# A change to a kernel

A Trainium2 kernel in raw Bass. Each change is traced through the code before it is run; then its result is given, and at the end why.

## The inputs

From the reference program:

~~~python
kernel_name = 'mk_xattn_ffn_d1_seqx_r4_4e300c'
~~~

The reference program's inputs, by name, type and shape:

~~~text
x: float32 [16, 100, 512]
ctx_2048: float32 [16, 361, 512]
mask_BxS2_bf1: bool [16, 361]
L0_xattn_Wq: float32 [512, 512]
L0_xattn_Wk: float32 [512, 128]
L0_xattn_Wv: float32 [512, 128]
L0_xattn_Wo: float32 [512, 512]
L0_ffn_w_gate_up: float32 [4096, 512]
L0_ffn_w_proj: float32 [512, 2048]
~~~

## The kernel

This version passes the check below. Parts that the changes do not touch are left out, as marked.

~~~python
from contextlib import ExitStack
import concourse.bass as bass
import numpy as np
from concourse import mybir
F32 = mybir.dt.float32
F16 = mybir.dt.float16
BF16 = mybir.dt.bfloat16
U8 = mybir.dt.uint8
ALU = mybir.AluOpType
ACT = mybir.ActivationFunctionType
AX = mybir.AxisListType
P = 128
B, SQ, D = 16, 100, 512
SK = 361
G, HPG, DH = 4, 4, 32
NH = G * HPG
HID = 2048
TOK = B * SQ
KC = D // P
KT = -(-SK // P)
SKP = KT * P
NM = HID // P
CH = 512
CHUNKS = [min(CH, TOK - c * CH) for c in range(-(-TOK // CH))]
TILES = [[min(P, n - i * P) for i in range(-(-n // P))] for n in CHUNKS]
UNIT = 1024
NU_GU, NU = NM, NM + NM * D // UNIT
NC = len(CHUNKS)
NT = sum(len(t) for t in TILES)
FIRST = [sum(len(t) for t in TILES[:c]) for c in range(NC)]
SEGMENTS = [[(0, 8, 2)], [(0, 3, 18), (3, 8, None)], [(0, 8, None)], [(0, 8, None)]]
WS = 64.0
ZS = 256.0
LN_EPS = 1e-5
RMS_EPS = float(np.finfo(np.float32).eps)
PSHIFT = float(10 * np.log(2))
SCORE_SCALE = 1.0 / float(np.sqrt(DH))
SCALE_MIN = 9.9837779998779297e-09
MASK_Q, MASK_K = 2048.0, 65504.0
ROW_AUX, ROW_MAX = 96, 126
def count(per, pair, parity, extra):
    return pair * (2 * per) + (per * parity + extra)
def xattn_ffn(nc, x, ctxT, mask, wq, wk, wv, wo, w_gu, w_p, qaux, kaux, kpos, ident_h,
              block_h, ones_h, out):
    with ExitStack() as ctx:
        def sb(name, shape, dt):
            return ctx.enter_context(nc.sbuf_tensor(name, shape, dt))
        def sem(name):
            return ctx.enter_context(nc.semaphore(name))
        q_dram = nc.dram_tensor("q_dram", (2, HPG, P, TOK), F16, kind="Internal").ap()
        k_dram = nc.dram_tensor("k_dram", (2, 2, P, SKP), F16, kind="Internal").ap()
        kvar_dram = nc.dram_tensor("kvar_dram", (B, 3, SKP), F16, kind="Internal").ap()
        any_dram = nc.dram_tensor("any_dram", (B, 1), F32, kind="Internal").ap()
        ident = sb("ident", [P, P], F32)
        block64 = sb("block64", [P, P], F16)
# ... lines 56 to 68 left out
        def carve(name, words):
            tile, at = sb(name, [P, words], F32), [0]
            def part(n):
                at[0] += n
                assert at[0] <= words
                return tile[:, at[0] - n:at[0]]
            return tile, part, at
# ... lines 76 to 89 left out
        kvar = one[0:B, 5888:5888 + 3 * SKP // 2].bitcast(F16).rearrange("p (r s) -> p r s", r=3)
# ... lines 91 to 96 left out
        kst = part(G * SKP).bitcast(F16).rearrange("p (b g s) -> p b g s", b=2, g=G)
# ... lines 98 to 114 left out
        psW = ctx.enter_context(nc.psum_tensor("psW", [P, 2, 2, 512], F32))
        psB = ctx.enter_context(nc.psum_tensor("psB", [P, 2, 512], F32))
        psO = ctx.enter_context(nc.psum_tensor("psO", [P, 2, 512], F32))
        const_ld, flag_w, flag_ld, any_done, kvar_done = (
            sem(n) for n in "const_ld flag_w flag_ld any_done kvar_done".split())
# ... lines 120 to 125 left out
        ctxh_done, ctxl_done, k_ps, kh_done, kl_done, v_ps, vh_done, vl_done, k_wr = (
            sem(n) for n in "ctxh_done ctxl_done k_ps kh_done kl_done v_ps vh_done vl_done k_wr".split())
        a_ps, max_done, mt_ps, mc_done, mh_done, ml_done, b_ps, exp_done = (
            sem(n) for n in "a_ps max_done mt_ps mc_done mh_done ml_done b_ps exp_done".split())
        ph_v, ph_a, pl_p, pl_v, pv_done, rs_done, o_done, oh_done, ol_done = (
            sem(n) for n in "ph_v ph_a pl_p pl_v pv_done rs_done o_done oh_done ol_done".split())
# ... lines 132 to 142 left out
        k_rd = [sem(f"k_rd{i}") for i in range(2)]
# ... lines 144 to 148 left out
        def tile_list(c):
            return [(FIRST[c] + i, i, n) for i, n in enumerate(TILES[c])]
        def x_loads(rnd, c, i):
            before = sum(1 for r in range(2) for cc in range(NC) if (r, cc) < (rnd, c)
                         and cc % 2 == c % 2 and i < len(TILES[cc]))
            return 16 * (before + 1)
        def pipeline(fori, step):
            for j in (-2, -1, 0, 1):
                step(*(known(j + d) for d in range(4)))
            with fori(1, B // 2 - 2) as pair:
                for parity in range(2):
                    step(*((pair + (parity + d) // 2, (parity + d) % 2, 2) for d in range(4)))
            for j in range(B - 4, B):
                step(*(known(j + d) for d in range(4)))
        def known(b):
            return (b // 2, b % 2, b) if 0 <= b < B else None
        def hidden(fori, c, body):
            for lo, hi, unit in SEGMENTS[c]:
                if lo == 0 and c == 0:
                    body(0, None if unit is None else unit, True)
                    lo = 1
                with fori(lo, hi) as i:
                    body(2 * i, None if unit is None else unit + 2 * i, False)
        block = ctx.enter_context(nc.Block())
        @block.sync
        def _(sp):
            def wait(*waits):
                waits = [(s, v if isinstance(v, int) else sp.snap(sp.to_reg(v))) for s, v in waits]
                for s, v in waits:
                    sp.wait_ge(s, v)
            def load_x(rnd, c):
                for T, i, n in tile_list(c):
                    sl = (c % 2) * 4 + i
                    if rnd == 0 and c >= 2:
                        sp.wait_ge(z_done, FIRST[c - 2] + i + 1)
                    if rnd == 1 and c < 2:
                        sp.wait_ge(z_done, NT)
                    if rnd == 1 and c >= 2:
                        sp.wait_ge(y_st[sl], 16)
                    sp.dma_start(xs[0:n, c % 2, i, :], x_rows[T * P:T * P + n, :]).then_inc(x_ld[sl], 16)
# ... lines 189 to 194 left out
            for b in range(2):
                sp.dma_start(kst[ROW_AUX:P, b, :, :], kaux).then_inc(const_ld, 16)
                sp.dma_start(qst[ROW_AUX:P, b, :, :], qaux).then_inc(const_ld, 16)
            sp.dma_start(block64[:, :], block_h).then_inc(const_ld, 16)
            sp.dma_start(key_ones[:, :, :], ones_h).then_inc(const_ld, 16)
            sp.wait_ge(any_done, 2)
            sp.dma_start(any_dram, anyk[:, 1:2]).then_inc(flag_w, 16)
            sp.wait_ge(kvar_done, 4)
            sp.dma_start(kvar_dram, kvar).then_inc(flag_w, 16)
            sp.wait_ge(flag_w, 32)
            sp.dma_start(flag[:, :], any_dram.rearrange("b a -> a b").to_broadcast([P, B])
                         ).then_inc(flag_ld, 16)
            for i, w in ((1, wk), (2, wv), (3, wo)):
                sp.wait_ge(w_ld, 16 * i)
                sp.dma_start(w32[i], w).then_inc(w_ld, 16)
            sp.wait_ge(set_done, 4)
            def load_ctx(st):
                pair, par, b = st
                if b >= 2:
                    wait((ctxh_done, count(1, pair, par, -1)),
                         (ctxl_done, count(1, pair, par, -1)))
                sp.dma_start(ctx32[:, par, :, 0:SK], ctxT[2 * pair + par]).then_inc(ctx_ld[par], 16)
# ... lines 217 to 223 left out
                if c + 2 < NC:
                    load_x(0, c + 2)
            sp.wait_ge(q_wr, 32 * NC)
            def stack_k(st):
                pair, par, b = st
                for half in range(2):
                    wait(((kh_done, kl_done)[half], count(1, pair, par, 1)))
                    sp.dma_start(k_dram[par, half], kh_s[:, half, :]).then_inc(k_wr, 16)
                wait((k_wr, count(32, pair, par, 32)),
                     *([(b_ps, count(12, pair, par, -12))] if b >= 2 else []))
                for r, half in enumerate((0, 0, 1)):
                    sp.dma_start(kst[r * DH:(r + 1) * DH, par, :, :],
                                 k_dram[par, half].rearrange("(g d) s -> d g s", g=G)
                                 ).then_inc(k_rd[par], 16)
                for g in range(G):
                    sp.dma_start(kst[ROW_AUX:ROW_AUX + 3, par, g, :],
                                 kvar_dram[2 * pair + par]).then_inc(k_rd[par], 16)
            def stack_q(st):
                pair, par, b = st
                for r, half in enumerate((0, 1, 0)):
                    sp.dma_start(qst[r * DH:(r + 1) * DH, par, :, :],
                                 q_dram[half].rearrange("a (g d) t -> d (a g) t", g=G)
                                 [:, :, bass.ds((2 * pair + par) * SQ, SQ)]).then_inc(q_rd[par], 16)
            def max_rows(st):
                pair, par, b = st
                for half in range(2):
                    wait(((mh_done, ml_done)[half], count(1, pair, par, 1)))
                    sp.dma_start(qst[ROW_MAX + half:ROW_MAX + half + 1, par, :, :],
                                 mrow[:, half, :]).then_inc(m_rd[par], 16)
            def step(s3, s2, s1, s0):
                if s0 and s0[2] >= 2:
                    load_ctx(s0)
                if s1:
                    stack_k(s1)
                    stack_q(s1)
                if s2:
                    max_rows(s2)
            pipeline(sp.Fori, step)
            def fetch(unit, par, src, base, first):
                if not first:
                    wait((wb_done, unit - 1), (wa_done, unit - 1), (wg_done, unit - 1))
                sp.dma_start(wraw[:, par, :], src[unit - base]).then_inc(raw_ld[par], 16)
# ... lines 266 to 286 left out
        def _(pool):
# ... lines 288 to 292 left out
            def rstd_of(k, n):
                pool.wait_ge(aggr_done, k + 1)
                if k >= 2:
                    pool.wait_ge(z_done, k - 1)
                nc.gpsimd.tensor_scalar(ve[0:n, k % 2, :], mv[0:n, k % 2, 1:2], 1.0, LN_EPS,
                                        ALU.mult, ALU.add).then_inc(eps_added, 1)
                pool.wait_ge(eps_added, k + 1)
                nc.gpsimd.tensor_tensor(rstd[0:n, k % 2, :], ve[0:n, k % 2, :], minus_half[0:n, :],
                                        ALU.pow).then_inc(rstd_done, 1)
            for c in range(NC):
                for T, i, n in tile_list(c):
                    rstd_of(T, n)
            def ctx_low(st):
                pair, par, b = st
                pool.wait_ge(ctxh_done, count(1, pair, par, 1))
                if b >= 2:
                    pool.wait_ge(v_ps, count(1, pair, par, -1))
                nc.gpsimd.tensor_tensor(ctxs[:, par, 1, :, :], ctx32[:, par, :, :], ctxs[:, par, 0, :, :],
                                        ALU.subtract).then_inc(ctxl_done, 1)
            def p_low(st, t):
                pair, par, b = st
                pool.wait_ge(ph_v, count(2, pair, par, t + 1))
                if b >= 1:
                    pool.wait_ge(pv_done, count(3, pair, par, t - 2))
                nc.gpsimd.tensor_tensor(pl[:, t, :, :], p32[:, t, :, :], ph[:, t, :, :],
                                        ALU.subtract).then_inc(pl_p, 1)
            def step(s3, s2, s1, s0):
                if s1 and s1[2] == 0:
                    ctx_low(s1)
                if s3:
                    p_low(s3, 0)
                    p_low(s3, 1)
                if s0:
                    ctx_low(s0)
            pipeline(pool.Fori, step)
            for c, n in enumerate(CHUNKS):
                for T, i, rows in tile_list(c):
                    rstd_of(NT + T, rows)
                if c:
                    pool.wait_ge(rms_ps, c)
                nc.gpsimd.memset(acc[:, :], 0.0).then_inc(acc_zero, 1)
                pool.wait_ge(acc_zero, c + 1)
                def add_squares(m0, quant, first):
                    for par in range(2):
                        pool.wait_ge(sq_done, m0 + (NM * c + par + 1))
                        if not (first and par == 0):
                            pool.wait_ge(acc_done, m0 + (NM * c + par))
                        nc.gpsimd.tensor_tensor(acc[:, 0:n], acc[:, 0:n], sqb[:, par, 0:n], ALU.add
                                                ).then_inc(acc_done, 1)
                hidden(pool.Fori, c, add_squares)
        @block.scalar
        def _(act):
            def fixed(v):
                return v if isinstance(v, int) else act.snap(act.to_reg(v))
            def z_high(k, bank, i, n, scale):
                act.wait_ge(zt_ps, k + 1)
                nc.scalar.activation(zT[:, 0, :, i * P:i * P + n],
                                     psO[:, bank, :].rearrange("p (k t) -> p k t", k=KC)[:, :, 0:n],
                                     ACT.Copy, scale=scale).then_inc(zh_done, 1)
# ... lines 352 to 369 left out
            def ctx_high(st):
                pair, par, b = st
                act.wait_ge(ctx_ld[par], pair * 16 + 16)
                if b >= 2:
                    act.wait_ge(v_ps, count(1, pair, par, -1))
                    act.wait_ge(ctxl_done, count(1, pair, par, -1))
                nc.scalar.activation(ctxs[:, par, 0, :, :], ctx32[:, par, :, :], ACT.Copy).then_inc(ctxh_done, 1)
            def k_high(st):
                pair, par, b = st
                act.wait_ge(k_ps, count(1, pair, par, 1))
                if b >= 1:
                    act.wait_ge(k_wr, count(32, pair, par, 0))
                else:
                    act.wait_ge(flag_ld, 16)
                nc.scalar.activation(kh_s[:, 0, :], psW[:, 1, 0, 0:SKP], ACT.Copy,
                                     scale=flag[:, bass.ds(fixed(2 * pair + par), 1)]).then_inc(kh_done, 1)
            def v_high(st):
                pair, par, b = st
                act.wait_ge(v_ps, count(1, pair, par, 1))
                if b >= 2:
                    act.wait_ge(pv_done, count(3, pair, par, -3))
                nc.scalar.activation(vs[:, par, 0, :, :],
                                     psW[:, 1, 0, 0:SKP].rearrange("p (t n) -> p t n", t=KT),
                                     ACT.Copy, scale=1.0 / WS).then_inc(vh_done, 1)
            def exp(st, t, g):
                pair, par, b = st
                n = 4 * t + g
                act.wait_ge(b_ps, count(12, pair, par, n + 1))
                if b == 0 and n == 0:
                    act.wait_ge(w_hi, 4)
                    act.wait_ge(w_lo, 4)
                    act.wait_ge(flag_w, 32)
                if b >= 1 and g == 0:
                    if t < 2:
                        act.wait_ge(pl_p, count(2, pair, par, t - 1))
                    else:
                        act.wait_ge(pl_v, count(1, pair, par, 0))
                nc.scalar.activation(p32[:, t, g, :], psB[:, n % 2, 0:400], ACT.Exp).then_inc(exp_done, 1)
            def p_high(st, t):
                pair, par, b = st
                act.wait_ge(exp_done, count(12, pair, par, 4 * t + 4))
                if b >= 1:
                    act.wait_ge(pv_done, count(3, pair, par, t - 2))
                    act.wait_ge(pl_v, count(1, pair, par, 0))
                nc.scalar.activation(ph[:, t, :, :], p32[:, t, :, :], ACT.Copy).then_inc(ph_a, 1)
            def o_high(st):
                pair, par, b = st
                act.wait_ge(o_done, count(1, pair, par, 1))
                nc.scalar.activation(oT[:, 0, :, bass.ds(fixed((2 * pair + par) * SQ), SQ)],
                                     o32.rearrange("p (a q) -> p a q", a=HPG), ACT.Copy).then_inc(oh_done, 1)
            def step(s3, s2, s1, s0):
                if s1 and s1[2] == 0:
                    ctx_high(s1)
                if s1:
                    k_high(s1)
                if s3:
                    for g in range(G):
                        exp(s3, 0, g)
                if s0:
                    ctx_high(s0)
                if s3:
                    for t in (1, 2):
                        for g in range(G):
                            exp(s3, t, g)
                    p_high(s3, 2)
                if s1:
                    v_high(s1)
                if s3:
                    o_high(s3)
            pipeline(act.Fori, step)
            def quant(unit, par):
                act.wait_ge(raw_ld[par], (unit - par) * 8 + 16)
                if not isinstance(unit, int) or unit:
                    act.wait_ge(w_ready, unit)
                nc.scalar.activation(wa2, wraw[:, par, :], ACT.Abs, scale=2.0).then_inc(wa_done, 1)
                nc.scalar.activation(wb, wraw[:, par, :], ACT.Copy).then_inc(wb_done, 1)
                nc.scalar.activation(wsg, wraw[:, par, :], ACT.Sign).then_inc(wg_done, 1)
            def norm_high(c, m, par):
                act.wait_ge(n_done, m + (NM * c + 1))
                m = fixed(m)
                nc.scalar.activation(hn[:, 0, m, 0:CHUNKS[c]], h32[:, m, 0:CHUNKS[c]], ACT.Copy
                                     ).then_inc(nh_done, 1)
            def hn_free(c):
                act.wait_ge(proj_ps, FIRST[c] + len(TILES[c]))
            def root(c):
                act.wait_ge(rt_done, c + 1)
                nc.scalar.activation(rinv[:, 0:CHUNKS[c]], rinv[:, 0:CHUNKS[c]], ACT.Sqrt
                                     ).then_inc(sqrt_done, 1)
# ... lines 458 to 491 left out
        def _(dve):
            V = nc.vector
            def normalise(k, c, i, n, second):
                if second:
                    dve.wait_ge(x1_done, k - NT + 1)
                else:
                    dve.wait_ge(x_ld[(c % 2) * 4 + i], x_loads(0, c, i))
                if k >= 2:
                    dve.wait_ge(rstd_done, k - 1)
                    dve.wait_ge(z_done, k - 1)
                V.bn_stats(stats[0:n, k % 2, :], xs[0:n, c % 2, i, :]).then_inc(stats_done, 1)
                dve.wait_ge(stats_done, k + 1)
                V.bn_aggr(mv[0:n, k % 2, :], stats[0:n, k % 2, :]).then_inc(aggr_done, 1)
            def z_of(k, c, i, n):
                dve.wait_ge(rstd_done, k + 1)
                if k >= 2:
                    dve.wait_ge(zt_ps, k - 1)
                V.tensor_scalar(zrow[0:n, k % 2, :], xs[0:n, c % 2, i, :], mv[0:n, k % 2, 0:1],
                                rstd[0:n, k % 2, :], ALU.subtract, ALU.mult).then_inc(z_done, 1)
            def z_low(k, bank, i, n, scale):
                dve.wait_ge(zh_done, k + 1)
                V.scalar_tensor_tensor(out=zT[:, 1, :, i * P:i * P + n],
                                       in0=psO[:, bank, :].rearrange("p (k t) -> p k t", k=KC)[:, :, 0:n],
                                       scalar=scale, in1=zT[:, 0, :, i * P:i * P + n],
                                       op0=ALU.mult, op1=ALU.subtract).then_inc(zl_done, 1)
            w_low = (wq_s[:, :, :, :], wkv_s[:, :, 0, :, :], wkv_s[:, :, 1, :, :], wo_s[:, :, :, :])
            def split_w(i):
                dve.wait_ge(w_hi, i + 1)
                V.scalar_tensor_tensor(out=w_low[i][:, 1, :, :], in0=w32[i], scalar=WS,
                                       in1=w_low[i][:, 0, :, :], op0=ALU.mult, op1=ALU.subtract
                                       ).then_inc(w_lo, 1)
# ... lines 523 to 536 left out
            for c, cols in enumerate(CHUNKS):
# ... lines 538 to 552 left out
                for hh in range(HPG):
                    dve.wait_ge(qh_done, HPG * c + hh + 1)
                    V.scalar_tensor_tensor(out=qstage[:, 1, hh, 0:cols], in0=psW[:, hh // 2, hh % 2, 0:cols],
                                           scalar=SCORE_SCALE / WS, in1=qstage[:, 0, hh, 0:cols],
                                           op0=ALU.mult, op1=ALU.subtract).then_inc(ql_done, 1)
            def k_low(st):
                pair, par, b = st
                dve.wait_ge(kh_done, count(1, pair, par, 1))
                if b >= 1:
                    dve.wait_ge(k_wr, count(32, pair, par, 0))
                V.scalar_tensor_tensor(out=kh_s[:, 1, :], in0=psW[:, 1, 0, 0:SKP],
                                       scalar=flag[:, bass.ds(2 * pair + par, 1)], in1=kh_s[:, 0, :],
                                       op0=ALU.mult, op1=ALU.subtract).then_inc(kl_done, 1)
            def v_low(st):
                pair, par, b = st
                dve.wait_ge(vh_done, count(1, pair, par, 1))
                V.scalar_tensor_tensor(out=vs[:, par, 1, :, :],
                                       in0=psW[:, 1, 0, 0:SKP].rearrange("p (t n) -> p t n", t=KT),
                                       scalar=1.0 / WS, in1=vs[:, par, 0, :, :],
                                       op0=ALU.mult, op1=ALU.subtract).then_inc(vl_done, 1)
            def maxima(st, u):
                pair, par, b = st
                dve.wait_ge(a_ps, count(8, pair, par, u + 1))
                if b >= 1 and u == 0:
                    dve.wait_ge(mt_ps, count(1, pair, par, 0))
                V.tensor_reduce(mx[0:SQ, 2 * u:2 * u + 2], psW[0:SQ, u % 2, :, 0:SK], AX.X, ALU.max,
                                negate=True).then_inc(max_done, 1)
            def max_split(st):
                pair, par, b = st
                dve.wait_ge(mt_ps, count(1, pair, par, 1))
                if b >= 1:
                    before = pair if par else pair - 1
                    dve.wait_ge(ml_done, count(1, pair, par, 0))
                    dve.wait_ge(m_rd[1 - par], before * 32 + 32)
                V.tensor_scalar(mc[:, :], psW[0:NH, 0, 0, 0:SQ], PSHIFT, None, ALU.add).then_inc(mc_done, 1)
                dve.wait_ge(mc_done, count(1, pair, par, 1))
                V.tensor_copy(mrow[:, 0, :], mc[:, :]).then_inc(mh_done, 1)
                dve.wait_ge(mh_done, count(1, pair, par, 1))
                V.tensor_tensor(mrow[:, 1, :], mc[:, :], mrow[:, 0, :], ALU.subtract).then_inc(ml_done, 1)
            def p_high(st, t):
                pair, par, b = st
                dve.wait_ge(exp_done, count(12, pair, par, 4 * t + 4))
                if b >= 1:
                    dve.wait_ge(pv_done, count(3, pair, par, t - 2))
                V.tensor_copy(ph[:, t, :, :], p32[:, t, :, :]).then_inc(ph_v, 1)
            def p_low(st, t):
                pair, par, b = st
                dve.wait_ge(ph_a, count(1, pair, par, 1))
                if b >= 1:
                    dve.wait_ge(pv_done, count(3, pair, par, t - 2))
                V.tensor_tensor(pl[:, t, :, :], p32[:, t, :, :], ph[:, t, :, :], ALU.subtract).then_inc(pl_v, 1)
            def attended(st):
                pair, par, b = st
                dve.wait_ge(pv_done, count(3, pair, par, 3))
                if b >= 1:
                    dve.wait_ge(o_done, count(1, pair, par, 0))
                V.reciprocal(rsum, psO[:, 1, 0:400]).then_inc(rs_done, 1)
                dve.wait_ge(rs_done, count(1, pair, par, 1))
                if b >= 1:
                    dve.wait_ge(oh_done, count(1, pair, par, 0))
                    dve.wait_ge(ol_done, count(1, pair, par, 0))
                V.tensor_tensor(o32, psO[:, 0, 0:400], rsum, ALU.mult).then_inc(o_done, 1)
            def o_low(st):
                pair, par, b = st
                dve.wait_ge(oh_done, count(1, pair, par, 1))
                at = bass.ds((2 * pair + par) * SQ, SQ)
                V.tensor_tensor(oT[:, 1, :, at], o32.rearrange("p (a q) -> p a q", a=HPG), oT[:, 0, :, at],
                                ALU.subtract).then_inc(ol_done, 1)
            def step(s3, s2, s1, s0):
                if s1:
                    k_low(s1)
                for u in range(8):
                    if s2:
                        maxima(s2, u)
                    if s3 and u == 2:
                        p_high(s3, 0)
                    if s3 and u == 5:
                        p_high(s3, 1)
                if s2:
                    max_split(s2)
                if s3:
                    p_low(s3, 2)
                    attended(s3)
                if s1:
                    v_low(s1)
                if s3:
                    o_low(s3)
            pipeline(dve.Fori, step)
            def quant(unit, par):
                dve.wait_ge(quant_ps, unit + 1)
                V.tensor_scalar(wsc, psB[:, :, :].rearrange("p a n -> p (a n)"), SCALE_MIN, None, ALU.max
                                ).then_inc(scale_done, 1)
                dve.wait_ge(scale_done, unit + 1)
                V.tensor_tensor(wa2, wa2, wsc, ALU.is_gt).then_inc(mk_done, 1)
                dve.wait_ge(wg_done, unit + 1)
                V.tensor_tensor(wsg, wsg, wsc, ALU.mult).then_inc(sw_done, 1)
                dve.wait_ge(mk_done, unit + 1)
                dve.wait_ge(sw_done, unit + 1)
                V.tensor_tensor(wsg, wsg, wa2, ALU.mult).then_inc(wh_done, 1)
                dve.wait_ge(wh_done, unit + 1)
                V.tensor_tensor(wsg, wsg, wb, ALU.subtract).then_inc(wd_done, 1)
                dve.wait_ge(wd_done, unit + 1)
                V.tensor_tensor(w_ffn[:, unit, :], wb, wsg, ALU.add).then_inc(w_ready, 1)
            def norm(c, m):
                n = CHUNKS[c]
                V.scalar_tensor_tensor(out=h32[:, m, 0:n], in0=h32[:, m, 0:n], scalar=ZS, in1=rinv[:, 0:n],
                                       op0=ALU.mult, op1=ALU.mult).then_inc(n_done, 1)
            def norm_low(c, m):
                n = CHUNKS[c]
                dve.wait_ge(nh_done, m + (NM * c + 1))
                V.tensor_tensor(hn[:, 1, m, 0:n], h32[:, m, 0:n], hn[:, 0, m, 0:n], ALU.subtract
                                ).then_inc(nl_done, 1)
            def inverse_rms(c):
                n = CHUNKS[c]
                dve.wait_ge(rms_ps, c + 1)
                if c:
                    dve.wait_ge(n_done, NM * c)
                V.tensor_scalar(rinv[:, 0:n], psO[:, 1, 0:n], 1.0 / HID, RMS_EPS, ALU.mult, ALU.add
                                ).then_inc(rt_done, 1)
                dve.wait_ge(sqrt_done, c + 1)
                V.reciprocal(rinv[:, 0:n], rinv[:, 0:n]).then_inc(rinv_done, 1)
                dve.wait_ge(rinv_done, c + 1)
                if c:
                    dve.wait_ge(proj_ps, FIRST[c])
            def result(c):
                for T, i, n in tile_list(c):
                    dve.wait_ge(proj_ps, T + 1)
                    V.scalar_tensor_tensor(out=xs[0:n, c % 2, i, :], in0=psO[0:n, i % 2, :], scalar=1.0 / ZS,
                                           in1=xs[0:n, c % 2, i, :], op0=ALU.mult, op1=ALU.add
                                           ).then_inc(y_done, 1)
# ... lines 683 to 728 left out
        def _(pe):
            def product(dst, pairs):
                for i, (left, right) in enumerate(pairs):
                    last = nc.tensor.matmul(dst, left, right, start=(i == 0), stop=(i == len(pairs) - 1))
                return last
            HALVES = ((0, 0), (0, 1), (1, 0))
            def turn(k, bank, n):
                pe.wait_ge(z_done, k + 1)
                for kk in range(KC):
                    last = nc.tensor.transpose(psO[:, bank, kk * P:kk * P + n],
                                               zrow[0:n, k % 2, kk * P:(kk + 1) * P], ident[0:n, 0:n])
                last.then_inc(zt_ps, 1)
            pe.wait_ge(const_ld, 16 * 7)
            for c, cols in enumerate(CHUNKS):
# ... lines 743 to 754 left out
            def k_proj(st):
                pair, par, b = st
                pe.wait_ge(ctxl_done, count(1, pair, par, 1))
                if b == 0:
                    pe.wait_ge(w_lo, 3)
                    pe.wait_ge(ql_done, HPG * NC)
                else:
                    pe.wait_ge(vl_done, count(1, pair, par, 0))
                product(psW[:, 1, 0, 0:SKP],
                        [(wkv_s[:, a, 0, k, :], ctxs[:, par, h, k, :])
                         for k in range(KC) for a, h in HALVES]).then_inc(k_ps, 1)
            def v_proj(st):
                pair, par, b = st
                pe.wait_ge(kl_done, count(1, pair, par, 1))
                if b >= 1:
                    pe.wait_ge(max_done, count(8, pair, par, 0))
                for t in range(KT):
                    last = product(psW[:, 1, 0, t * P:(t + 1) * P],
                                   [(ctxs[:, par, h, k, t * P:(t + 1) * P], wkv_s[:, a, 1, k, :])
                                    for k in range(KC) for a, h in HALVES])
                last.then_inc(v_ps, 1)
            def score_rows(st, u):
                pair, par, b = st
                if u == 0:
                    pe.wait_ge(k_rd[par], pair * 112 + 112)
                    pe.wait_ge(q_rd[par], pair * 48 + 48)
                    if b >= 1:
                        pe.wait_ge(mc_done, count(1, pair, par, 0))
                elif u == 1:
                    if b < B - 1:
                        pe.wait_ge(kl_done, count(1, pair, par, 2))
                    else:
                        pe.wait_ge(vl_done, B)
                else:
                    pe.wait_ge(max_done, count(8, pair, par, u - 1))
                for e in range(2):
                    n = 2 * u + e
                    last = nc.tensor.matmul(psW[0:SQ, u % 2, e, 0:SK], qst[0:ROW_MAX, par, n, :],
                                            kst[0:ROW_MAX, par, n % G, 0:SK], start=True, stop=True)
                last.then_inc(a_ps, 1)
            def max_turn(st):
                pair, par, b = st
                pe.wait_ge(max_done, count(8, pair, par, 8))
                nc.tensor.transpose(psW[0:NH, 0, 0, 0:SQ], mx[0:SQ, :], ident[0:SQ, 0:SQ]).then_inc(mt_ps, 1)
            def score_cols(st, n):
                pair, par, b = st
                t, g = n // G, n % G
                if n == 0:
                    pe.wait_ge(m_rd[par], pair * 32 + 32)
                if n >= 2 or b >= 1:
                    pe.wait_ge(exp_done, count(12, pair, par, n - 1))
                nc.tensor.matmul(psB[:, n % 2, 0:400], kst[:, par, g, t * P:(t + 1) * P],
                                 qst[:, par, :, :].rearrange("p (a g) q -> p a g q", g=G)[:, :, g, :],
                                 start=True, stop=True).then_inc(b_ps, 1)
            def attend(st, t):
                pair, par, b = st
                if t == 0:
                    pe.wait_ge(vl_done, count(1, pair, par, 1))
                    if b >= 1:
                        pe.wait_ge(o_done, count(1, pair, par, 0))
                if t < 2:
                    pe.wait_ge(pl_p, count(2, pair, par, t + 1))
                else:
                    pe.wait_ge(pl_v, count(1, pair, par, 1))
                ones = key_ones[:, 1 if t == KT - 1 else 0, :]
                for bank, half, probs in ((0, 0, ph), (0, 0, pl), (0, 1, ph), (1, None, ph), (1, None, pl)):
                    for g in range(G):
                        left = ones if half is None else vs[:, par, half, t, g * DH:(g + 1) * DH]
                        last = nc.tensor.matmul(
                            psO[g * DH:(g + 1) * DH, bank, 0:400], left, probs[:, t, g, :],
                            start=(t == 0 and probs is ph and half != 1),
                            stop=(t == KT - 1 and (half == 1 or (half is None and probs is pl))))
                last.then_inc(pv_done, 1)
            def step(s3, s2, s1, s0):
                if s1:
                    k_proj(s1)
                order = "B B A B A B A B A B A B A B 0 A B A B T B B 1 2".split()
                n = u = 0
                for what in order:
                    if what == "B":
                        if s3:
                            score_cols(s3, n)
                        n += 1
                    elif what == "A":
                        if s2:
                            score_rows(s2, u)
                        u += 1
                    elif what == "T":
                        if s2:
                            max_turn(s2)
                    elif s3:
                        attend(s3, int(what))
                if s1:
                    v_proj(s1)
            pipeline(pe.Fori, step)
            def project(T, c, i, n):
                pe.wait_ge(w_lo, 4)
                if T:
                    pe.wait_ge(x1_done, T)
                if T == 0:
                    pe.wait_ge(ol_done, B)
                if c >= 2:
                    pe.wait_ge(y_done, FIRST[c - 1])
                at = c * CH + i * P
                product(psO[0:n, 0, :], [(oT[:, a, k, at:at + n], wo_s[:, b, k, :])
                                         for k in range(KC) for a, b in HALVES]).then_inc(wo_ps, 1)
            def scales(unit, par):
                pe.wait_ge(wa_done, unit + 1)
                if isinstance(unit, int) and unit == 0:
                    pe.wait_ge(exp_done, 12 * B)
                else:
                    pe.wait_ge(scale_done, unit)
                for e in range(2):
                    last = nc.tensor.matmul(psB[:, e, :], block64[:, :], wa2[:, e * 512:(e + 1) * 512],
                                            start=True, stop=True)
                last.then_inc(quant_ps, 1)
            def square_sums(c):
                pe.wait_ge(acc_done, NM * (c + 1))
                if c == NC - 1:
                    pe.wait_ge(y_done, FIRST[c])
                pe.wait_ge(zl_done, NT + FIRST[min(c + 1, NC - 1)] + len(TILES[min(c + 1, NC - 1)]))
                nc.tensor.matmul(psO[:, 1, 0:CHUNKS[c]], onesf[:, :], acc[:, 0:CHUNKS[c]],
                                 start=True, stop=True).then_inc(rms_ps, 1)
# ... lines 878 to 893 left out
            for c, n in enumerate(CHUNKS):
# ... lines 895 to 910 left out
                def body(m0, unit, first):
                    for par in range(2):
                        if unit is not None:
                            scales(unit + par, par)
                        M = m0 + (NM * c + par)
# ... lines 916 to 929 left out
_OUTS = [((B, SQ, D), "float32")]
# ... lines 931 to 933 left out
    order = [g * HPG + a for a in range(HPG) for g in range(G)]
# ... lines 935 to 955 left out
def layouts(x, ctx_2048, mask_BxS2_bf1, L0_xattn_Wq, L0_xattn_Wk, L0_xattn_Wv, L0_xattn_Wo,
            L0_ffn_w_gate_up, L0_ffn_w_proj):
    def rows(w):
        return w.reshape(KC, P, -1).transpose(1, 0, 2)
    wq = L0_xattn_Wq.reshape(KC, P, G, HPG, DH).transpose(1, 0, 3, 2, 4).reshape(P, KC, D)
    wo = L0_xattn_Wo.reshape(G, HPG, DH, D).transpose(0, 2, 1, 3).reshape(P, HPG, D)
    gu = L0_ffn_w_gate_up.reshape(2, NM, P, KC, P).transpose(1, 4, 3, 0, 2).reshape(NM, P, UNIT)
    p = L0_ffn_w_proj.reshape(D, NM // 2, 2, P).transpose(1, 3, 2, 0).reshape(NM // 2, P, UNIT)
    return {"x": x, "ctxT": ctx_2048.reshape(B, SK, KC, P).transpose(0, 3, 2, 1),
            "mask": mask_BxS2_bf1.view(np.uint8), "wq": wq, "wk": rows(L0_xattn_Wk),
            "wv": rows(L0_xattn_Wv), "wo": wo, "w_gu": gu, "w_p": p}
def kernel(**inputs):
# ... lines 968 to 971 left out
    for name, a in {**layouts(**{k: np.asarray(v) for k, v in inputs.items()}), **constants()}.items():
        a = np.ascontiguousarray(a)
        arrays[f"in_{name}"] = a
        args.append(nc.dram_tensor(f"in_{name}", a.shape, mybir.dt.from_np(a.dtype), kind="ExternalInput").ap())
    for i, (shape, dtype) in enumerate(_OUTS):
        args.append(nc.dram_tensor(f"out_{i}", shape, mybir.dt.from_np(np.dtype(dtype)), kind="ExternalOutput").ap())
# ... lines 978 to 981 left out
~~~

## The check

Each version is built for the chip and then run in the instruction-level simulator with its race detector on. The run must end, and the outputs must be finite and agree with the reference within bounds. A version can fail by a data race, a semaphore race, a deadlock, NaN or inf, wrong values, a read of memory that it has not written, or a refusal by the build. The simulator fills memory that was never written with NaN and refuses most reads of bytes that still belong to an earlier tile.

## Change 1, to the kernel above

~~~diff
--- before.py
+++ after.py
@@ -49,7 +49,7 @@
             return ctx.enter_context(nc.semaphore(name))
         q_dram = nc.dram_tensor("q_dram", (2, HPG, P, TOK), F16, kind="Internal").ap()
         k_dram = nc.dram_tensor("k_dram", (2, 2, P, SKP), F16, kind="Internal").ap()
-        kvar_dram = nc.dram_tensor("kvar_dram", (B, 3, SKP), F16, kind="Internal").ap()
+        kvar_dram = nc.dram_tensor("kvar_dram", (B, 3, G, SKP), F16, kind="Internal").ap()
         any_dram = nc.dram_tensor("any_dram", (B, 1), F32, kind="Internal").ap()
         ident = sb("ident", [P, P], F32)
         block64 = sb("block64", [P, P], F16)
@@ -153,13 +153,13 @@
                          and cc % 2 == c % 2 and i < len(TILES[cc]))
             return 16 * (before + 1)
         def pipeline(fori, step):
-            for j in (-2, -1, 0, 1):
-                step(*(known(j + d) for d in range(4)))
+            for j in (-3, -2, -1, 0, 1):
+                step(*(known(j + d) for d in range(-1, 4)))
             with fori(1, B // 2 - 2) as pair:
                 for parity in range(2):
-                    step(*((pair + (parity + d) // 2, (parity + d) % 2, 2) for d in range(4)))
-            for j in range(B - 4, B):
-                step(*(known(j + d) for d in range(4)))
+                    step(*((pair + (parity + d) // 2, (parity + d) % 2, 2) for d in range(-1, 4)))
+            for j in range(B - 4, B + 1):
+                step(*(known(j + d) for d in range(-1, 4)))
         def known(b):
             return (b // 2, b % 2, b) if 0 <= b < B else None
         def hidden(fori, c, body):
@@ -200,8 +200,9 @@
             sp.wait_ge(any_done, 2)
             sp.dma_start(any_dram, anyk[:, 1:2]).then_inc(flag_w, 16)
             sp.wait_ge(kvar_done, 4)
-            sp.dma_start(kvar_dram, kvar).then_inc(flag_w, 16)
-            sp.wait_ge(flag_w, 32)
+            for g in range(G):
+                sp.dma_start(kvar_dram[:, :, g, :], kvar).then_inc(flag_w, 16)
+            sp.wait_ge(flag_w, 16 * (G + 1))
             sp.dma_start(flag[:, :], any_dram.rearrange("b a -> a b").to_broadcast([P, B])
                          ).then_inc(flag_ld, 16)
             for i, w in ((1, wk), (2, wv), (3, wo)):
@@ -224,20 +225,21 @@
                 if c + 2 < NC:
                     load_x(0, c + 2)
             sp.wait_ge(q_wr, 32 * NC)
-            def stack_k(st):
+            def write_k(st):
                 pair, par, b = st
                 for half in range(2):
                     wait(((kh_done, kl_done)[half], count(1, pair, par, 1)))
                     sp.dma_start(k_dram[par, half], kh_s[:, half, :]).then_inc(k_wr, 16)
+            def stack_k(st):
+                pair, par, b = st
                 wait((k_wr, count(32, pair, par, 32)),
                      *([(b_ps, count(12, pair, par, -12))] if b >= 2 else []))
                 for r, half in enumerate((0, 0, 1)):
                     sp.dma_start(kst[r * DH:(r + 1) * DH, par, :, :],
                                  k_dram[par, half].rearrange("(g d) s -> d g s", g=G)
                                  ).then_inc(k_rd[par], 16)
-                for g in range(G):
-                    sp.dma_start(kst[ROW_AUX:ROW_AUX + 3, par, g, :],
-                                 kvar_dram[2 * pair + par]).then_inc(k_rd[par], 16)
+                sp.dma_start(kst[ROW_AUX:ROW_AUX + 3, par, :, :], kvar_dram[2 * pair + par]
+                             ).then_inc(k_rd[par], 16)
             def stack_q(st):
                 pair, par, b = st
                 for r, half in enumerate((0, 1, 0)):
@@ -250,14 +252,15 @@
                     wait(((mh_done, ml_done)[half], count(1, pair, par, 1)))
                     sp.dma_start(qst[ROW_MAX + half:ROW_MAX + half + 1, par, :, :],
                                  mrow[:, half, :]).then_inc(m_rd[par], 16)
-            def step(s3, s2, s1, s0):
-                if s0 and s0[2] >= 2:
-                    load_ctx(s0)
-                if s1:
-                    stack_k(s1)
-                    stack_q(s1)
-                if s2:
-                    max_rows(s2)
+            def step(m1, s0, p1, p2, p3):
+                if p3 and p3[2] >= 2:
+                    load_ctx(p3)
+                if p2:
+                    write_k(p2)
+                    stack_k(p2)
+                    stack_q(p2)
+                if p1:
+                    max_rows(p1)
             pipeline(sp.Fori, step)
             def fetch(unit, par, src, base, first):
                 if not first:
@@ -311,19 +314,21 @@
                                         ALU.subtract).then_inc(ctxl_done, 1)
             def p_low(st, t):
                 pair, par, b = st
-                pool.wait_ge(ph_v, count(2, pair, par, t + 1))
+                if t == 0:
+                    pool.wait_ge(ph_v, count(1, pair, par, 1))
+                else:
+                    pool.wait_ge(ph_a, count(2, pair, par, 1))
                 if b >= 1:
                     pool.wait_ge(pv_done, count(3, pair, par, t - 2))
                 nc.gpsimd.tensor_tensor(pl[:, t, :, :], p32[:, t, :, :], ph[:, t, :, :],
                                         ALU.subtract).then_inc(pl_p, 1)
-            def step(s3, s2, s1, s0):
-                if s1 and s1[2] == 0:
-                    ctx_low(s1)
-                if s3:
-                    p_low(s3, 0)
-                    p_low(s3, 1)
+            def step(m1, s0, p1, p2, p3):
                 if s0:
-                    ctx_low(s0)
+                    p_low(s0, 0)
+                if p3:
+                    ctx_low(p3)
+                if s0:
+                    p_low(s0, 1)
             pipeline(pool.Fori, step)
             for c, n in enumerate(CHUNKS):
                 for T, i, rows in tile_list(c):
@@ -389,7 +394,7 @@
                 if b >= 2:
                     act.wait_ge(pv_done, count(3, pair, par, -3))
                 nc.scalar.activation(vs[:, par, 0, :, :],
-                                     psW[:, 1, 0, 0:SKP].rearrange("p (t n) -> p t n", t=KT),
+                                     psW[:, 1, 1, 0:SKP].rearrange("p (t n) -> p t n", t=KT),
                                      ACT.Copy, scale=1.0 / WS).then_inc(vh_done, 1)
             def exp(st, t, g):
                 pair, par, b = st
@@ -398,7 +403,7 @@
                 if b == 0 and n == 0:
                     act.wait_ge(w_hi, 4)
                     act.wait_ge(w_lo, 4)
-                    act.wait_ge(flag_w, 32)
+                    act.wait_ge(flag_w, 16 * (G + 1))
                 if b >= 1 and g == 0:
                     if t < 2:
                         act.wait_ge(pl_p, count(2, pair, par, t - 1))
@@ -410,32 +415,32 @@
                 act.wait_ge(exp_done, count(12, pair, par, 4 * t + 4))
                 if b >= 1:
                     act.wait_ge(pv_done, count(3, pair, par, t - 2))
-                    act.wait_ge(pl_v, count(1, pair, par, 0))
                 nc.scalar.activation(ph[:, t, :, :], p32[:, t, :, :], ACT.Copy).then_inc(ph_a, 1)
             def o_high(st):
                 pair, par, b = st
                 act.wait_ge(o_done, count(1, pair, par, 1))
                 nc.scalar.activation(oT[:, 0, :, bass.ds(fixed((2 * pair + par) * SQ), SQ)],
                                      o32.rearrange("p (a q) -> p a q", a=HPG), ACT.Copy).then_inc(oh_done, 1)
-            def step(s3, s2, s1, s0):
-                if s1 and s1[2] == 0:
-                    ctx_high(s1)
-                if s1:
-                    k_high(s1)
-                if s3:
+            def step(m1, s0, p1, p2, p3):
+                if p2:
+                    k_high(p2)
+                if s0:
                     for g in range(G):
-                        exp(s3, 0, g)
+                        exp(s0, 0, g)
+                if p1:
+                    v_high(p1)
+                if p3:
+                    ctx_high(p3)
                 if s0:
-                    ctx_high(s0)
-                if s3:
-                    for t in (1, 2):
-                        for g in range(G):
-                            exp(s3, t, g)
-                    p_high(s3, 2)
-                if s1:
-                    v_high(s1)
-                if s3:
-                    o_high(s3)
+                    for g in range(G):
+                        exp(s0, 1, g)
+                    p_high(s0, 1)
+                if m1:
+                    o_high(m1)
+                if s0:
+                    for g in range(G):
+                        exp(s0, 2, g)
+                    p_high(s0, 2)
             pipeline(act.Fori, step)
             def quant(unit, par):
                 act.wait_ge(raw_ld[par], (unit - par) * 8 + 16)
@@ -567,7 +572,7 @@
                 pair, par, b = st
                 dve.wait_ge(vh_done, count(1, pair, par, 1))
                 V.scalar_tensor_tensor(out=vs[:, par, 1, :, :],
-                                       in0=psW[:, 1, 0, 0:SKP].rearrange("p (t n) -> p t n", t=KT),
+                                       in0=psW[:, 1, 1, 0:SKP].rearrange("p (t n) -> p t n", t=KT),
                                        scalar=1.0 / WS, in1=vs[:, par, 0, :, :],
                                        op0=ALU.mult, op1=ALU.subtract).then_inc(vl_done, 1)
             def maxima(st, u):
@@ -597,7 +602,7 @@
                 V.tensor_copy(ph[:, t, :, :], p32[:, t, :, :]).then_inc(ph_v, 1)
             def p_low(st, t):
                 pair, par, b = st
-                dve.wait_ge(ph_a, count(1, pair, par, 1))
+                dve.wait_ge(ph_a, count(2, pair, par, 2))
                 if b >= 1:
                     dve.wait_ge(pv_done, count(3, pair, par, t - 2))
                 V.tensor_tensor(pl[:, t, :, :], p32[:, t, :, :], ph[:, t, :, :], ALU.subtract).then_inc(pl_v, 1)
@@ -618,25 +623,24 @@
                 at = bass.ds((2 * pair + par) * SQ, SQ)
                 V.tensor_tensor(oT[:, 1, :, at], o32.rearrange("p (a q) -> p a q", a=HPG), oT[:, 0, :, at],
                                 ALU.subtract).then_inc(ol_done, 1)
-            def step(s3, s2, s1, s0):
-                if s1:
-                    k_low(s1)
-                for u in range(8):
-                    if s2:
-                        maxima(s2, u)
-                    if s3 and u == 2:
-                        p_high(s3, 0)
-                    if s3 and u == 5:
-                        p_high(s3, 1)
-                if s2:
-                    max_split(s2)
-                if s3:
-                    p_low(s3, 2)
-                    attended(s3)
-                if s1:
-                    v_low(s1)
-                if s3:
-                    o_low(s3)
+            def step(m1, s0, p1, p2, p3):
+                if m1:
+                    p_low(m1, 2)
+                if p2:
+                    k_low(p2)
+                if m1:
+                    attended(m1)
+                if s0:
+                    p_high(s0, 0)
+                if p1:
+                    v_low(p1)
+                    maxima(p1, 0)
+                if m1:
+                    o_low(m1)
+                if p1:
+                    for u in range(1, 8):
+                        maxima(p1, u)
+                    max_split(p1)
             pipeline(dve.Fori, step)
             def quant(unit, par):
                 dve.wait_ge(quant_ps, unit + 1)
@@ -758,33 +762,33 @@
                 if b == 0:
                     pe.wait_ge(w_lo, 3)
                     pe.wait_ge(ql_done, HPG * NC)
+                elif b == 1:
+                    pe.wait_ge(kl_done, 1)
                 else:
-                    pe.wait_ge(vl_done, count(1, pair, par, 0))
+                    pe.wait_ge(max_done, count(8, pair, par, -8))
                 product(psW[:, 1, 0, 0:SKP],
                         [(wkv_s[:, a, 0, k, :], ctxs[:, par, h, k, :])
                          for k in range(KC) for a, h in HALVES]).then_inc(k_ps, 1)
             def v_proj(st):
                 pair, par, b = st
-                pe.wait_ge(kl_done, count(1, pair, par, 1))
                 if b >= 1:
                     pe.wait_ge(max_done, count(8, pair, par, 0))
                 for t in range(KT):
-                    last = product(psW[:, 1, 0, t * P:(t + 1) * P],
+                    last = product(psW[:, 1, 1, t * P:(t + 1) * P],
                                    [(ctxs[:, par, h, k, t * P:(t + 1) * P], wkv_s[:, a, 1, k, :])
                                     for k in range(KC) for a, h in HALVES])
                 last.then_inc(v_ps, 1)
             def score_rows(st, u):
                 pair, par, b = st
                 if u == 0:
-                    pe.wait_ge(k_rd[par], pair * 112 + 112)
+                    pe.wait_ge(k_rd[par], pair * 64 + 64)
                     pe.wait_ge(q_rd[par], pair * 48 + 48)
                     if b >= 1:
                         pe.wait_ge(mc_done, count(1, pair, par, 0))
                 elif u == 1:
+                    pe.wait_ge(vl_done, count(1, pair, par, 1))
                     if b < B - 1:
                         pe.wait_ge(kl_done, count(1, pair, par, 2))
-                    else:
-                        pe.wait_ge(vl_done, B)
                 else:
                     pe.wait_ge(max_done, count(8, pair, par, u - 1))
                 for e in range(2):
@@ -825,27 +829,32 @@
                             start=(t == 0 and probs is ph and half != 1),
                             stop=(t == KT - 1 and (half == 1 or (half is None and probs is pl))))
                 last.then_inc(pv_done, 1)
-            def step(s3, s2, s1, s0):
-                if s1:
-                    k_proj(s1)
-                order = "B B A B A B A B A B A B A B 0 A B A B T B B 1 2".split()
+            def step(m1, s0, p1, p2, p3):
+                if p2:
+                    k_proj(p2)
+                if m1:
+                    attend(m1, 1)
                 n = u = 0
-                for what in order:
+                for what in "B B 2 B B V A B A B A B A B A B A B A B 0 A B T".split():
                     if what == "B":
-                        if s3:
-                            score_cols(s3, n)
+                        if s0:
+                            score_cols(s0, n)
                         n += 1
                     elif what == "A":
-                        if s2:
-                            score_rows(s2, u)
+                        if p1:
+                            score_rows(p1, u)
                         u += 1
+                    elif what == "V":
+                        if p1:
+                            v_proj(p1)
                     elif what == "T":
-                        if s2:
-                            max_turn(s2)
-                    elif s3:
-                        attend(s3, int(what))
-                if s1:
-                    v_proj(s1)
+                        if p1:
+                            max_turn(p1)
+                    elif what == "2":
+                        if m1:
+                            attend(m1, 2)
+                    elif s0:
+                        attend(s0, 0)
             pipeline(pe.Fori, step)
             def project(T, c, i, n):
                 pe.wait_ge(w_lo, 4)
~~~

### Trace

Step 1. The hunks in order.
- `kvar_dram` becomes (B,3,G,SKP).
- `pipeline` passes five states (j-1 to j+3), with prologue j=-3..1, loop j=2..11 and epilogue j=12..16.
- `flag_w` now reaches 16*(G+1)=80, fed by four kvar stores.
- SP: `write_k` is split from `stack_k`, and one DMA replaces four for the kvar rows, so `k_rd` gains 64 per tile.
- Pool: `p_low` waits on `ph_v` (1 per tile) or `ph_a` (2 per tile), and the step is reordered.
- ACT: `v_high` reads psW bank (1,1); `p_high` loses a `pl_v` wait; the step is reordered and `o_high(m1)` moves.
- DVE: `v_low` reads bank (1,1), `p_low` waits for `ph_a` at 2b+2, and the step is reordered.
- PE: the waits of `k_proj`, `v_proj` and `score_rows` change; the order string changes; attend 1 and 2 move to m1.

Step 2. State indices. For parity 0 and d=-1, `(parity + d) // 2` is -1 and `(parity + d) % 2` is 1, so m1 = (pair-1, 1), which is tile j-1. At j=-3 only p3=0 exists. At j=16 only m1=15 exists. Every tile passes each position once. The loop labels b as 2 although m1 is really tile 1 at j=2; the m1 functions test only `b >= 1`, so the label agrees.

Step 3. kvar. The slice `kvar_dram[:, :, g, :]` is (16,3,384), the same shape as kvar. The destination `kst[ROW_AUX:ROW_AUX + 3, par, :, :]` is (3,4,384), equal to `kvar_dram[b]`; its partitions lie in dim 0. Total `flag_w` is 16+64=80, and both printed waits ask for 80, which is the full sum of all increments. `k_rd` per tile is 3*16+16=64, matching `pair * 64 + 64`.

Step 4. psW bank (1,0). `k_proj(b)` waits for `max_done` at 8(b-1), so all maxima through tile b-2 are done. Is `k_low(b-1)` ordered before it? `score_rows(b-2,1)` earlier on PE waited for `kl_done` at b. For b=1, `kl_done` ≥ 1 covers it; for b=0, `ql_done` does.

Step 5. psW bank (1,1). `v_proj(b)` waits for `max_done` at 8b, which covers the maxima of b-1. `score_rows(b-1,1)` waited for `vl_done` at b, so `v_low(b-1)` is also over. `score_rows(b,1)` waits for both `vl_done` b+1 and `kl_done` b+2 before rewriting banks (1,0) and (1,1). K readers and V writes now use different banks, so dropping the `kl_done` wait in `v_proj` exposes no collision.

Step 6. Probability counters. `ph_v` is 1 per tile and `p_low(.,0)` waits for b+1. ACT produces `ph_a` as 2b+1 for t=1 and 2b+2 for t=2; Pool and DVE wait for exactly those. For `ph[:, t]` reuse, `pv_done` at 3b+t-2 means attend(b-1,t) finished. The removed `pl_v` wait protected ph[2] from the DVE's `p_low` of tile b-1; attend(b-1,2) itself waits for `pl_v` at b, and `pv_done` follows it. These holds are sufficient.

Step 7. vs and psO. `v_high(b)` waits for `pv_done` at 3b-3, so tile b-2 is fully attended. Attend(s0,0) waits for `o_done` at b, so both psO banks were read for tile b-1. PE issues no other psO write between attend(b,0) and attend(b,1).

Step 8. Progress in the early steps. For j=-3 to 0 there is no m1 (at j=0, m1 would be tile -1), so `o_low` and `o_high` are absent. At j=0: s0=0, p1=1, p2=2. DVE runs `v_low(1)`, then `maxima(1,0)` to `maxima(1,7)` with nothing between. PE alternates A and B, and A3 needs `max_done` 8+2=10, which DVE delivers freely. This step finishes.

Step 9. Step j=1: m1=0, s0=1, p1=2, p2=3, p3=4. The PE order is B0 B1 attend2 B2 B3 V A0 B4 A1 B5 A2 B6 A3 B7 A4 and so on.
- `attend(0,1)`, B0, B1 and `attend(0,2)` pass: `p_low(0,2)` is first on DVE and `ph_a`=2 exists.
- ACT takes `k_high(3)` and exp n=0..3, giving `exp_done` 16. `v_high(2)` follows `v_proj(2)`, with `pv_done` 3 present. `ctx_high(4)` needs `v_ps` 3, present after `v_proj(2)`.
- DVE takes `k_low(3)`, `attended(0)`, `p_high(1,0)`, `v_low(2)` and `maxima(2,0)`, giving `max_done` 17.

Step 10. Can `maxima(2,1)` be reached? The DVE order is `maxima(p1, 0)`, then `o_low(m1)`, then `for u in range(1, 8)`. `o_low(0)` has `dve.wait_ge(oh_done, count(1, pair, par, 1))`, so `oh_done` ≥ 1. Only `o_high(0)` on ACT raises it. On ACT, `o_high(m1)` stands after `exp(s0, 1, g)` for g=0..3 and `p_high(s0, 1)`. The last of those, n=7, waits for `b_ps` at 12+8=20, which B7 raises.

Step 11. Can PE reach B7? A3 stands directly before it. In `score_rows`, u=3 takes the else branch: `max_done` ≥ count(8,1,0,2)=18. A0 needs no current maxima, A1 needs only `vl_done` 3 and `kl_done` 4, A2 needs 17, and A3 needs 18. `maxima(2,1)` alone produces the 18th increment, since `maxima` adds one per u and tiles 0 and 1 account for 16. The cycle is A3 → `maxima(2,1)` → `o_low(0)` → `o_high(0)` → exp n=7 → B7 → A3.

Step 12. Does any queue allow an escape? The Trainium skill's TensorE page states that MATMULs start in program order, with only LDWEIGHTS pulled ahead, and that ACT and DVE are strict FIFO. PE's wait precedes both A3 and B7, so B7 cannot pass it. `oh_done` has no other printed producer in this phase. Timing cannot change the cycle.

Step 13. Remaining places. SP `stack_k(3)` waits for `b_ps` 24 at this step, so it is held as well but forms no separate cause. The ctxs reuse waits (`v_ps` at b-1, `ctxl_done` at b-1) and the `m_rd` wait in `max_split` keep their tile offsets. Slots of `kst` and `qst` are rewritten only after `b_ps` reaches 12(b-1). No race was found in the steps that complete before j=1.

Step 14. Weighing. The buffer and bank moves are covered, while the circular wait at j=1 holds on every schedule and stops PE, ACT and DVE before any output is produced. The forecast is a deadlock.

Verdict before the run: it deadlocks (chance of passing: 2 in 100).

### Result

The version deadlocked.

~~~text
DeadlockException: Deadlock detected!
simulate(): machine quiescent with 38 timeline(s) still parked — deadlock:
  core 0 I-1034: parked on SemWait { wait: SyncWait { sync_type: semaphore, id: 141, ant_name: Some("b_ps"), wait_mode: sem_ge_imm, wait_value: Some(20), wait_reg: None }, receive_overhead_ns: 8 }
  core 0 I-175: parked on SemWait { wait: SyncWait { sync_type: semaphore, id: 141, ant_name: Some("b_ps"), wait_mode: sem_ge_imm, wait_value: Some(24), wait_reg: None }, receive_overhead_ns: 0 }
  core 0 I-2390: parked on SemWait { wait: SyncWait { sync_type: semaphore, id: 150, ant_name: Some("oh_done"), wait_mode: sem_ge_imm, wait_value: Some(1), wait_reg: None }, receive_overhead_ns: 7 }
[cut]
~~~

## Trying a fix

Step 11 found this cycle. I-2390 (`oh_done` 1) is `o_low(0)`, I-1034 (`b_ps` 20) is exp n=7, and I-175 (`b_ps` 24) is step 13's held `stack_k(3)`; the list is cut. `o_low` must follow `maxima(p1, 1)`; the step's end satisfies that.

~~~diff
--- before.py
+++ after.py
@@ -636,10 +636,10 @@
                     v_low(p1)
                     maxima(p1, 0)
-                if m1:
-                    o_low(m1)
                 if p1:
                     for u in range(1, 8):
                         maxima(p1, u)
                     max_split(p1)
+                if m1:
+                    o_low(m1)
             pipeline(dve.Fori, step)
             def quant(unit, par):
~~~

`maxima(2,1)` now precedes `o_low(0)`, so A3 gets `max_done` 18, B7 runs, and ACT reaches `o_high(0)`. The maxima and `max_split` need nothing from `ol_done`. The next `attended` still waits for `ol_done` before rewriting `o32`, and that increment lies earlier in the DVE queue. No count or space total changes. The remaining risk is a second fault after j=1, or one in the left-out lines. Chance of passing: 88 in 100.

The patched version passed the check.

The pass confirms the cure: the run ends with no race and right values; the patched version was not run on a chip. "`o_low` must follow `maxima(p1, 1)`" is too strong: by the code, `o_high(m1)` ahead of `exp(s0, 1, g)` would also open the cycle. The end of the step is later than that cause needs: `o_low` can no longer run between the maxima, and follows `max_split`.

## Why change 1 failed

The rule comes from the code: each engine block is an in-order program of waits, so a wait may not stand ahead of work that its own producer needs. Before the change, `o_low(s3)` ended the DVE step, behind all the maxima.

A chip would likely hang too (not run): the Trainium skill's TensorE page gives strict FIFO for ACT and DVE and in-order MATMULs.

The trace in hindsight. The forecast of a deadlock was right, and by the real cause. Steps 10 and 11 decided it, and their arithmetic recounts correctly. Step 13 rightly set the SP wait aside as a follower. The patched version keeps every changed wait and bank move, and no second fault showed in the simulator. The cycle lies in printed lines; that no left-out line raises `oh_done` first was assumed, and the parked `oh_done` wait bears it out.

To carry over. When software-pipeline stages are reordered on several in-order engines, start with the first step where all stages are live and follow each newly placed wait to its producer's position in that engine's order, through to the starting engine.
